# Layer-0 edge phase: the location and index copies move from ScalarE to GpSimd, and ScalarE gets an early Exp

A Trainium2 kernel in raw Bass, reviewed for correctness before it was run.

## The reference

~~~python
import numpy as np
import jax
import jax.numpy as jnp
def _softmax(x, axis=-1):
    return jax.nn.softmax(x, axis=axis)
def _gelu(x):
    return jax.nn.gelu(x, approximate=True)
def _silu(x):
    return jax.nn.silu(x)
def _sigmoid(x):
    return jax.nn.sigmoid(x)
def _layernorm(x, axis=-1, eps=1e-05):
    m = jnp.mean(x, axis=axis, keepdims=True)
    v = jnp.var(x, axis=axis, keepdims=True)
    return (x - m) / jnp.sqrt(v + eps)
def _scatter_add(tgt, idx, src, axis=0):
    return tgt.at[idx].add(src)
def _segment_sum(src, seg, n):
    return jax.ops.segment_sum(src, seg, n)
kernel_name = 'mk_gnn_preln_d4_gnn_r8_8381df'
def setup_inputs(seed: int=0):
    np.random.seed(seed)
    _w = jnp.asarray
    def _rec_inputs():
        import jax
        import jax.numpy as jnp
        _gk = jax.random.key(seed)
        x = -0.000202 + 1 * jax.random.normal(jax.random.fold_in(_gk, 1), (6250, 128), jnp.float32)
        _s = jax.random.randint(jax.random.fold_in(_gk, 2), (100000,), 0, 6250, jnp.int32)
        _d = jax.random.randint(jax.random.fold_in(_gk, 3), (100000,), 0, 6250, jnp.int32)
        _loop = jnp.arange(6250, dtype=jnp.int32)
        src = jnp.concatenate([_s, _d, _loop])
        dst = jnp.concatenate([_d, _s, _loop])
        _o = jnp.argsort(dst, stable=True)
        src = src[_o]
        dst = dst[_o]
        edge_attr_128 = -8.16379e-05 + 0.999858 * jax.random.normal(jax.random.fold_in(_gk, 11), (206250, 128), jnp.float32)
        return (x, src, dst, edge_attr_128)
    x, src, dst, edge_attr_128 = _rec_inputs()
    def _L0_gnn_setup():
        import jax, jax.numpy as jnp
        import numpy as np
        N_NODES = 6250
        N_EDGES = 100000
        DIM = 128
        key = jax.random.key(seed)
        k1, k2, k3, k4, k5, k6 = jax.random.split(key, 6)
        x = jax.random.normal(k1, (N_NODES, DIM), dtype=jnp.float32)
        edge_index = jax.random.randint(k2, (2, N_EDGES), 0, N_NODES, dtype=jnp.int64)
        W_w = jax.random.normal(k3, (DIM, DIM), dtype=jnp.float32) * (1.0 / np.sqrt(DIM))
        W_b = jax.random.normal(k4, (DIM,), dtype=jnp.float32) * 0.01
        a_w = jax.random.normal(k5, (2 * DIM, 1), dtype=jnp.float32) * (1.0 / np.sqrt(2 * DIM))
        a_b = jax.random.normal(k6, (1,), dtype=jnp.float32) * 0.01
        return {'x': x, 'edge_index': edge_index, 'W_w': W_w, 'W_b': W_b, 'a_w': a_w, 'a_b': a_b}
    _L0_gnn_all = _L0_gnn_setup()
    _L0_gnn_in = {k: v for k, v in _L0_gnn_all.items() if k in ('W_w', 'W_b', 'a_w', 'a_b')}
    del _L0_gnn_all
    def _L1_gnn_setup():
        import jax, jax.numpy as jnp
        import numpy as np
        N = 6250
        E = 100000
        D = 128
        H = 128
        LN_EPS = 1e-05
        def _layer_norm(x, gamma, beta):
            mu = jnp.mean(x, axis=-1, keepdims=True)
            var = jnp.mean(jnp.square(x - mu), axis=-1, keepdims=True)
            return (x - mu) * jax.lax.rsqrt(var + LN_EPS) * gamma + beta
        key = jax.random.key(seed)
        ks = jax.random.split(key, 9)
        s_d = 1.0 / np.sqrt(D)
        s_h = 1.0 / np.sqrt(H)
        return {'node_embeddings': jax.random.normal(ks[0], (N, D), dtype=jnp.float32), 'edge_embeddings': jax.random.normal(ks[1], (E, D), dtype=jnp.float32), 'edge_index_list': jax.random.randint(ks[2], (2, E), 0, N, dtype=jnp.int64), 'ln_gamma': jnp.ones((D,), dtype=jnp.float32), 'ln_beta': jnp.zeros((D,), dtype=jnp.float32), 'phi_w1': jax.random.normal(ks[3], (D, H), dtype=jnp.float32) * s_d, 'phi_b1': jnp.zeros((H,), dtype=jnp.float32), 'phi_w2': jax.random.normal(ks[4], (H, D), dtype=jnp.float32) * s_h, 'phi_b2': jnp.zeros((D,), dtype=jnp.float32), 'theta_w': jax.random.normal(ks[5], (D, D), dtype=jnp.float32) * s_d, 'theta_b': jnp.zeros((D,), dtype=jnp.float32)}
    _L1_gnn_all = _L1_gnn_setup()
    _L1_gnn_in = {k: v for k, v in _L1_gnn_all.items() if k in ('ln_gamma', 'ln_beta', 'phi_w1', 'phi_b1', 'phi_w2', 'phi_b2', 'theta_w', 'theta_b')}
    del _L1_gnn_all
    def _L2_gnn_setup():
        import jax, jax.numpy as jnp
        import numpy as np
        N = 12500
        E = 100000
        D = 128
        OUT = 128
        key = jax.random.key(seed)
        k = jax.random.split(key, 6)
        x = jax.random.normal(k[0], (N, D), dtype=jnp.float32)
        edge_index = jax.random.randint(k[1], (2, E), 0, N, dtype=jnp.int64)
        Wl = jax.random.normal(k[2], (D, OUT), dtype=jnp.float32) / np.sqrt(D)
        bl = jax.random.normal(k[3], (OUT,), dtype=jnp.float32) * 0.01
        Wr = jax.random.normal(k[4], (D, OUT), dtype=jnp.float32) / np.sqrt(D)
        br = jax.random.normal(k[5], (OUT,), dtype=jnp.float32) * 0.01
        return {'x': x, 'edge_index': edge_index, 'Wl': Wl, 'bl': bl, 'Wr': Wr, 'br': br}
    _L2_gnn_all = _L2_gnn_setup()
    _L2_gnn_in = {k: v for k, v in _L2_gnn_all.items() if k in ('Wl', 'bl', 'Wr', 'br')}
    del _L2_gnn_all
    def _L3_gnn_setup():
        import jax, jax.numpy as jnp
        import numpy as np
        N = 6250
        E = 100000
        IN = 128
        OUT = 32
        H = 4
        NEG_SLOPE = 0.2
        key = jax.random.key(seed)
        k1, k2, k3, k4, k5 = jax.random.split(key, 5)
        x = jax.random.normal(k1, (N, IN), dtype=jnp.float32)
        edge_index = jax.random.randint(k2, (2, E), 0, N, dtype=jnp.int32)
        W = jax.random.normal(k3, (H * OUT, IN), dtype=jnp.float32) * (1.0 / np.sqrt(IN))
        att_src = jax.random.normal(k4, (1, H, OUT), dtype=jnp.float32) * (1.0 / np.sqrt(OUT))
        att_dst = jax.random.normal(k5, (1, H, OUT), dtype=jnp.float32) * (1.0 / np.sqrt(OUT))
        bias = jnp.zeros((H * OUT,), dtype=jnp.float32)
        return {'x': x, 'edge_index': edge_index, 'W': W, 'att_src': att_src, 'att_dst': att_dst, 'bias': bias}
    _L3_gnn_all = _L3_gnn_setup()
    _L3_gnn_in = {k: v for k, v in _L3_gnn_all.items() if k in ('W', 'att_src', 'att_dst', 'bias')}
    del _L3_gnn_all
    return {'x': x, 'src': src, 'dst': dst, 'edge_attr_128': edge_attr_128, 'L0_gnn_W_w': _L0_gnn_in['W_w'], 'L0_gnn_W_b': _L0_gnn_in['W_b'], 'L0_gnn_a_w': _L0_gnn_in['a_w'], 'L0_gnn_a_b': _L0_gnn_in['a_b'], 'L1_gnn_ln_gamma': _L1_gnn_in['ln_gamma'], 'L1_gnn_ln_beta': _L1_gnn_in['ln_beta'], 'L1_gnn_phi_w1': _L1_gnn_in['phi_w1'], 'L1_gnn_phi_b1': _L1_gnn_in['phi_b1'], 'L1_gnn_phi_w2': _L1_gnn_in['phi_w2'], 'L1_gnn_phi_b2': _L1_gnn_in['phi_b2'], 'L1_gnn_theta_w': _L1_gnn_in['theta_w'], 'L1_gnn_theta_b': _L1_gnn_in['theta_b'], 'L2_gnn_Wl': _L2_gnn_in['Wl'], 'L2_gnn_bl': _L2_gnn_in['bl'], 'L2_gnn_Wr': _L2_gnn_in['Wr'], 'L2_gnn_br': _L2_gnn_in['br'], 'L3_gnn_W': _L3_gnn_in['W'], 'L3_gnn_att_src': _L3_gnn_in['att_src'], 'L3_gnn_att_dst': _L3_gnn_in['att_dst'], 'L3_gnn_bias': _L3_gnn_in['bias']}
def reference(x, src, dst, edge_attr_128, L0_gnn_W_w, L0_gnn_W_b, L0_gnn_a_w, L0_gnn_a_b, L1_gnn_ln_gamma, L1_gnn_ln_beta, L1_gnn_phi_w1, L1_gnn_phi_b1, L1_gnn_phi_w2, L1_gnn_phi_b2, L1_gnn_theta_w, L1_gnn_theta_b, L2_gnn_Wl, L2_gnn_bl, L2_gnn_Wr, L2_gnn_br, L3_gnn_W, L3_gnn_att_src, L3_gnn_att_dst, L3_gnn_bias):
    import jax
    import jax.numpy as jnp
    def _L0_gnn_ref(x, edge_index, W_w, W_b, a_w, a_b):
        import jax, jax.numpy as jnp
        import numpy as np
        N_NODES = 6250
        N_EDGES = 100000
        DIM = 128
        h = x @ W_w + W_b
        row, col = (edge_index[0], edge_index[1])
        a_src, a_dst = (a_w[:DIM], a_w[DIM:])
        e = h[row] @ a_src + h[col] @ a_dst + a_b
        e = jax.nn.leaky_relu(e, negative_slope=0.01)
        attention = jax.nn.softmax(e, axis=0)
        msg = attention * h[col]
        out = jax.ops.segment_sum(msg, row, num_segments=N_NODES)
        return out
    def _L1_gnn_ref(node_embeddings, edge_embeddings, edge_index_list, ln_gamma, ln_beta, phi_w1, phi_b1, phi_w2, phi_b2, theta_w, theta_b):
        import jax, jax.numpy as jnp
        import numpy as np
        N = 6250
        E = 100000
        D = 128
        H = 128
        LN_EPS = 1e-05
        def _layer_norm(x, gamma, beta):
            mu = jnp.mean(x, axis=-1, keepdims=True)
            var = jnp.mean(jnp.square(x - mu), axis=-1, keepdims=True)
            return (x - mu) * jax.lax.rsqrt(var + LN_EPS) * gamma + beta
        silu = jax.nn.silu
        x = _layer_norm(node_embeddings, ln_gamma, ln_beta)
        center = edge_index_list[0]
        neigh = edge_index_list[1]
        x_c = x[center]
        x_n = x[neigh]
        s = edge_embeddings + x_c + x_n
        h = silu(s) @ phi_w1 + phi_b1
        theta_edge = silu(h) @ phi_w2 + phi_b2
        edge_msg = x_n * theta_edge
        agg = jax.ops.segment_sum(edge_msg, center, num_segments=N)
        out = silu(x + agg) @ theta_w + theta_b
        return out
    def _L2_gnn_ref(x, edge_index, Wl, bl, Wr, br):
        import jax, jax.numpy as jnp
        import numpy as np
        N = 12500
        E = 100000
        D = 128
        OUT = 128
        n = x.shape[0]
        tgt = edge_index[0]
        nbr = edge_index[1]
        agg_sum = jax.ops.segment_sum(x[nbr], tgt, num_segments=n)
        deg = jax.ops.segment_sum(jnp.ones((edge_index.shape[1],), x.dtype), tgt, num_segments=n)
        agg = agg_sum / jnp.maximum(deg, 1.0)[:, None]
        out = jax.nn.relu(x @ Wl + bl + agg @ Wr + br)
        norm = jnp.linalg.norm(out, axis=1, keepdims=True) + 1e-06
        return out / norm
    def _L3_gnn_ref(x, edge_index, W, att_src, att_dst, bias):
        import jax, jax.numpy as jnp
        import numpy as np
        N = 6250
        E = 100000
        IN = 128
        OUT = 32
        H = 4
        NEG_SLOPE = 0.2
        loop = jnp.arange(N, dtype=edge_index.dtype)
        src = jnp.concatenate([edge_index[0], loop])
        dst = jnp.concatenate([edge_index[1], loop])
        h = (x @ W.T).reshape(N, H, OUT)
        a_src = (h * att_src).sum(-1)
        a_dst = (h * att_dst).sum(-1)
        alpha = a_src[src] + a_dst[dst]
        alpha = jax.nn.leaky_relu(alpha, NEG_SLOPE)
        amax = jax.ops.segment_max(alpha, dst, num_segments=N)
        ex = jnp.exp(alpha - amax[dst])
        denom = jax.ops.segment_sum(ex, dst, num_segments=N)
        w = ex / denom[dst]
        msg = h[src] * w[:, :, None]
        out = jax.ops.segment_sum(msg, dst, num_segments=N)
        return out.reshape(N, H * OUT) + bias
    edge_index = jnp.stack([src, dst])
    h = jnp.maximum(_layernorm(x, axis=-1), 0.0)
    x = x + _L0_gnn_ref(h, edge_index, L0_gnn_W_w, L0_gnn_W_b, L0_gnn_a_w, L0_gnn_a_b)
    h = jnp.maximum(_layernorm(x, axis=-1), 0.0)
    x = x + _L1_gnn_ref(h, edge_attr_128, edge_index, L1_gnn_ln_gamma, L1_gnn_ln_beta, L1_gnn_phi_w1, L1_gnn_phi_b1, L1_gnn_phi_w2, L1_gnn_phi_b2, L1_gnn_theta_w, L1_gnn_theta_b)
    h = jnp.maximum(_layernorm(x, axis=-1), 0.0)
    x = x + _L2_gnn_ref(h, edge_index, L2_gnn_Wl, L2_gnn_bl, L2_gnn_Wr, L2_gnn_br)
    h = jnp.maximum(_layernorm(x, axis=-1), 0.0)
    x = x + _L3_gnn_ref(h, edge_index, L3_gnn_W, L3_gnn_att_src, L3_gnn_att_dst, L3_gnn_bias)
    return x
_drawn_inputs = setup_inputs
def setup_inputs(seed=0):
    import zlib
    import numpy as np
    out = dict(_drawn_inputs(seed))
    spreads = {'L1_gnn_ln_gamma': (1.0, 0.2),
     'L1_gnn_ln_beta': (0.0, 0.1),
     'L1_gnn_phi_b1': (0.0, 0.1),
     'L1_gnn_phi_b2': (0.0, 0.1),
     'L1_gnn_theta_b': (0.0, 0.351),
     'L3_gnn_bias': (0.0, 0.354)}
    factors = {'L0_gnn_W_w': 8.0,
     'L0_gnn_W_b': 8.0,
     'L0_gnn_a_w': 8.0,
     'L2_gnn_Wl': 3.646,
     'L2_gnn_bl': 8.0,
     'L2_gnn_Wr': 5.027,
     'L2_gnn_br': 8.0,
     'L3_gnn_att_src': 4.364,
     'L3_gnn_att_dst': 8.0}
    for name, (base, spread) in spreads.items():
        noise = np.random.default_rng([zlib.crc32(name.encode()), seed]).standard_normal(out[name].shape)
        drawn = base * np.exp(spread * noise) if base else spread * noise
        out[name] = jnp.asarray(drawn.astype(out[name].dtype))
    for name, factor in factors.items():
        out[name] = (out[name] * factor).astype(out[name].dtype)
    return out
~~~

## The kernel before

This version passed the check below.

Parts that the change does not touch are left out, as marked.

~~~python
import concourse.bass as bass
from concourse import mybir
from contextlib import ExitStack
F32 = mybir.dt.float32
I32 = mybir.dt.int32
BF16 = mybir.dt.bfloat16
ALU = mybir.AluOpType
ACT = mybir.ActivationFunctionType
AX = mybir.AxisListType
ENG = mybir.EngineType
P = 128
N, E, D = 6250, 206250, 128
HEADS, HEAD_DIM = 4, 32
NB = -(-N // P)
NP = NB * P
LAST = N - (NB - 1) * P
DUMMY = NP - 1
HALF = 16
PAIRS = HALF // 2
ET = 1616
E_LAST = E - (P - 1) * ET
NPAIR = -(-((E + NB * (2 * P - 1)) // (2 * P)) // (2 * PAIRS)) * 2 * PAIRS
NT = 2 * NPAIR
NH = NT // HALF
NTX = NT + 4 * HALF
SLOTS = NT * P
W = 132
ROW = D + W
NPX = NTX // 2
QC = NPX // P
UNUSED = NPX - -(-E // (2 * P))
NFILL = NB + UNUSED
NTR = 2 * (NPAIR + UNUSED + NB)
NBLK = NB + 1
EMPTY_DST = NB * P
FAR = -1.0e6
NEG = -1.0e30
BIG = 2.0 ** 100
FENCE = -2.0 ** 126
BY_PAIR = 2 * P + 1
IG = 16
NMEET = 4896
JR = 40
NJ = JR * P
TPP = NTX // P
XW = D + 2
assert NMEET % (3 * IG) == 0 and NMEET >= NTX + (NB - 1) * NB + (IG - 1) * NB and NJ >= NMEET + 2 * IG and NTX % P == 0 and QC * 2 == TPP
LN_EPS = 1e-5
assert (P * ET - E) <= HALF * P and NH % 2 == 0 and NPX % P == 0 and ET * P >= E + 2 * P
BLOCK_RANGE = "block numbers are clamped to 0..NB-1 where they are made"
# ... lines 51 to 54 left out
class PhaseSemaphores:
    def __init__(self, nc):
        self.nc, self.taken = nc, []
    def __call__(self):
        self.taken.append(self.nc.alloc_semaphore(fresh("sem")))
# ... lines 60 to 81 left out
def gnn_kernel(nc, ins, out):
    es = ExitStack()
    sb = lambda shape, dt=F32: es.enter_context(nc.sbuf_tensor(fresh("buf"), shape, dt))
    dram = lambda name, shape, dt=F32: nc.dram_tensor(name, shape, dt).ap()
# ... lines 86 to 104 left out
    with es:
# ... lines 106 to 119 left out
        with nc.sbuf_tensor([1, NPX], I32) as runs, nc.sbuf_tensor([1, 1], I32) as unsorted:
            with nc.sbuf_tensor([P, 3, ET], I32) as ends:
# ... lines 122 to 124 left out
        with nc.sbuf_tensor([P, NB, W], F32) as agg:
# ... lines 126 to 128 left out
        with nc.sbuf_tensor([P, NB, 3, D], BF16) as tab3, nc.sbuf_tensor([P, NPX], F32) as keep:
            l1_nodes(nc, c, ins, qtab[0:1, :], table1, tab3, keep, loc_by_src)
            l1_edges(nc, c, ins, blk_a, table1, rows, tab3, keep, loc_by_src, running)
        with nc.sbuf_tensor([P, NB, W], F32) as agg:
            c["agg"] = agg
            l1_finish(nc, c, ins, table1, running, last_pairs)
            with nc.sbuf_tensor([P, 2, NJ], BF16) as ends_of, nc.sbuf_tensor([1, NJ], I32) as dst_blk, nc.sbuf_tensor([1, NJ // IG], I32) as src_blk:
                l2_lists(nc, c, qtab, tile_rows, starts, meet_rows, ends_of, dst_blk, src_blk)
                with nc.sbuf_tensor([P, NB, 3, XW], BF16) as parts:
# ... lines 138 to 140 left out
        with nc.sbuf_tensor([P, NB, 2 * HEADS], F32) as seg:
            with nc.sbuf_tensor([P, NTX], F32) as final, nc.sbuf_tensor([P, NPX], F32) as fence, nc.sbuf_tensor([P, NPX, HEADS], F32) as adst:
# ... lines 143 to 147 left out
def constants_phase(nc, ins, c):
    x_sb, ident = c["x"], c["ident"]
    with nc.semaphore() as made, nc.semaphore() as loaded, nc.semaphore() as pool_chain, nc.Block() as block:
# ... lines 151 to 179 left out
def rank_phase(nc, c, ins, ends, blk_a, blk_b, last_pairs, last_pairs_b, runs, unsorted, rows, listed, by_loc, no_by_loc, ordered, qtab):
    es = ExitStack()
    sb = lambda shape, dt=F32: es.enter_context(nc.sbuf_tensor(fresh("buf"), shape, dt))
    sem = PhaseSemaphores(nc)
    es.callback(sem.give_back)
    G, BY_ACT = HALF // 2, NBLK // 2
    ones = c["ones"]
    with es:
# ... lines 188 to 202 left out
        ps = es.enter_context(nc.psum_tensor(fresh("psum"), [P, 3, 512], F32))
        psP = es.enter_context(nc.psum_tensor(fresh("psum"), [P, 4, 512], F32))
        marked, placed, place_zero = (sem() for _ in range(3))
        BANK = ET // 4
# ... lines 207 to 211 left out
        with nc.Block() as block:
# ... lines 213 to 239 left out
            def _(act):
# ... lines 241 to 250 left out
                for k in range(3):
                    act.wait_ge(answered, k + 1)
                    nc.scalar.copy(flat(sums[:]), ps[:, 2, 0:2 * P]).then_inc(given, 1)
            @block.gpsimd
            def _(pool):
# ... lines 256 to 403 left out
            def _(pe):
                def prefix(k):
                    pe.wait_ge(counted, k + 1)
                    nc.tensor.matmul(ps[:, 0, 0:NBLK], below[:], cnt[:], start=True, stop=True)
                    nc.tensor.matmul(ps[:, 1, 0:NBLK], ones[:], cnt[:], start=True, stop=True).then_inc(prefixed, 1)
                pe.wait_ge(consts, 1)
                prefix(0)
# ... lines 411 to 422 left out
                pe.wait_ge(counted_falls, 1)
                nc.tensor.matmul(ps[:, 2, 0:1], ones[:], falls[:], start=True, stop=True).then_inc(fell, 1)
                prefix(1)
                for k in range(3):
# ... lines 427 to 429 left out
                    nc.tensor.matmul(ps[:, 2, 0:P], below[:], held[:], start=True, stop=True)
                    nc.tensor.matmul(ps[:, 2, P:2 * P], ones[:], held[:], start=True, stop=True).then_inc(answered, 1)
            @block.vector
            def _(dve):
# ... lines 434 to 449 left out
                def count_sources(n):
                    STEP = 5
# ... lines 452 to 550 left out
def spread_phase(nc, ins, c, negm, blk_b, runs, unsorted, rows, listed, ordered, qtab, lists, loc_rows, fences, a_parts):
    es = ExitStack()
    sb = lambda shape, dt=F32: es.enter_context(nc.sbuf_tensor(fresh("buf"), shape, dt))
# ... lines 554 to 556 left out
    WT, G = D + 2, HALF // 2
    SCORE = D + D + 1
    assert NH % R == 0 and R * HALF <= 2 * NB and G * NB <= 512 and PAIRS == 8
    with es:
# ... lines 561 to 572 left out
        psT = es.enter_context(nc.psum_tensor(fresh("psum"), [P, 2, G * P], BF16))
        psX = es.enter_context(nc.psum_tensor(fresh("psum"), [P, 2, 512], F32))
        psS = es.enter_context(nc.psum_tensor(fresh("psum"), [P, 2, 512], F32))
        psM = es.enter_context(nc.psum_tensor(fresh("psum"), [P, 512], F32))
# ... lines 577 to 583 left out
        PLACE, SCORED = 17, 6
        NI = NH // R
# ... lines 586 to 593 left out
        with nc.Block() as block:
# ... lines 595 to 632 left out
            def _(pool):
                nc.gpsimd.iota(slot[:], [[1, 2]], base=0, channel_multiplier=2, allow_small_or_imprecise_dtypes=True)
                nc.gpsimd.iota(numbers[:], [[P, NB]], base=0, channel_multiplier=0, allow_small_or_imprecise_dtypes=True)
                nc.gpsimd.iota(dump[:], [[1, R * HALF]], base=2 * (NPAIR + UNUSED), channel_multiplier=NTR, allow_small_or_imprecise_dtypes=True).then_inc(consts, 1)
                with pool.Fori(0, NH // R) as i:
                    for h in range(R):
# ... lines 639 to 648 left out
            def _(act):
                def keep_dst(n, g):
                    act.wait_ge(dst_turned, 2 * n + (g + 5))
                    act.wait_ge(expanded, 8 * n + (4 * g + 4))
                    nc.scalar.copy(dstT[:, g, :], psT[:, 0, :]).then_inc(dst_kept, 1)
                def keep_src(n, g):
                    act.wait_ge(src_turned, 2 * n + (g + 5))
                    act.wait_ge(scored, 2 * n + (g + 1))
                    nc.scalar.copy(srcT[:, g, :], psT[:, 1, :]).then_inc(src_kept, 1)
                def evacuate(n, h, x):
                    act.wait_ge(expanded, 8 * n + (x + 9))
                    nc.scalar.copy(st[:, h, 2 * x:2 * x + 2, D:D + WT], psX[:, x % 2, 0:2 * WT].rearrange("p (t k) -> p t k", t=2)).then_inc(evacuated, 1)
                act.sem_inc(evacuated, 2)
                act.sem_inc(dst_kept, 1)
# ... lines 663 to 674 left out
                for g in range(QC):
                    act.wait_ge(loc_turned, g + 1)
                    nc.scalar.copy(loc_row[:, g].rearrange("p s k -> p (s k)"), psX[:, g % 2, 0:2 * P]).then_inc(loc_kept, 1)
                for g in range(QC):
                    act.wait_ge(final_turned, g + 1)
                    nc.scalar.copy(pairs_of(final_at, g), psS[:, g % 2, 0:2 * P].rearrange("p (s k) -> p s k", s=2)).then_inc(final_kept, 1)
            @block.tensor
            def _(pe):
# ... lines 683 to 736 left out
                pe.wait_ge(max_known, 1)
                nc.tensor.matmul(psM[:, P:P + 1], c["ones"][0:1, :], top1[:], start=True, stop=True).then_inc(max_spread, 1)
                pe.wait_ge(fenced, 1)
                for g in range(QC):
# ... lines 741 to 837 left out
def load_order_by_dst(nc, qtab, lists, idx, loc, final, fence):
    with (nc.sbuf_tensor([P, NPX], I32) as pair_blk, nc.semaphore() as loaded, nc.semaphore() as dve_chain, nc.Block() as block):
        @block.sync
        def _(sp):
            sp.dma_start(pair_blk[:], qtab[1:2, :].broadcast_to([P, NPX])).then_inc(loaded, 16)
            sp.dma_start(idx[:], lists[:, 0:NTX]).then_inc(loaded, 16)
            sp.dma_start(loc[:].bitcast(I32), lists[:, NTX:2 * NTX]).then_inc(loaded, 16)
            sp.dma_start(final[:].bitcast(I32), lists[:, 2 * NTX:3 * NTX]).then_inc(loaded, 16)
            sp.wait_ge(loaded, 64)
# ... lines 847 to 853 left out
KB = 7
assert NB % KB == 0
GB = 4
GROUPS = [(first, min(GB, NB - first)) for first in range(0, NB, GB)]
# ... lines 858 to 880 left out
class NodeProduct:
    def __init__(self, es, nc, sb, sem, terms):
        self.terms = terms
        self.hT = sb([P, 2, terms, GB * P])
        self.psT = es.enter_context(nc.psum_tensor(fresh("psum"), [P, 2, terms, 512], F32))
        self.psO = es.enter_context(nc.psum_tensor(fresh("psum"), [P, 2, 512], F32))
# ... lines 887 to 921 left out
def l0_nodes(nc, c, ins, a_src, a_parts, ends):
    es = ExitStack()
    sb = lambda shape, dt=F32: es.enter_context(nc.sbuf_tensor(fresh("buf"), shape, dt))
    sem = lambda: es.enter_context(nc.semaphore(fresh("sem")))
# ... lines 926 to 980 left out
                nc.vector.tensor_reduce(tab[:, :, D + 1:D + 2], tmp[:], AX.X, ALU.add)
                ch.link(nc.vector.tensor_copy(a_parts[:, :, 0:1], a_src[:]))
                ch.link(nc.vector.tensor_tensor(rest[:], a_src[:], a_parts[:, :, 0:1], ALU.subtract))
                ch.link(nc.vector.tensor_copy(a_parts[:, :, 1:2], rest[:]))
                ch.link(nc.vector.tensor_tensor(rest[:], rest[:], a_parts[:, :, 1:2], ALU.subtract))
                ch.link(nc.vector.tensor_copy(a_parts[:, :, 2:3], rest[:]))
def half_of(i, h, ahead=0, R=2):
    return i * (R * HALF) + (h + ahead) * HALF
def compared(nc, c, oh, locs, count):
    return nc.vector.tensor_tensor(oh, bc(c["iota"][:].unsqueeze(1), [P, count, P]), bc(locs.unsqueeze(2), [P, count, P]), ALU.is_equal)
def onehot(nc, c, oh, tile0):
    for t in range(HALF):
        last = nc.vector.tensor_scalar(oh[:, t, :], c["iota"][:], c["loc"][:, bass.ds(tile0 + t, 1)], None, ALU.is_equal)
    return last
def gather_half(nc, pool, table, stage, rows, sem, used):
    for t in range(HALF):
        nc.gpsimd.indirect_dma_start(rows[:, t, 0:used], None, table, bass.IndirectOffsetOnAxis(ap=stage[:, t:t + 1], axis=0)).then_inc(sem, 16)
def pair_blocks(nc, engine, blk, i, h, ahead=0, R=2):
    return nc.values_load_multi_w_load_instructions(
        blk[0:1, bass.ds(i * (R * PAIRS) + (h + ahead) * PAIRS, PAIRS)], engines=[engine], min_val=0, max_val=NB - 1,
        skip_runtime_bounds_check_because=BLOCK_RANGE)[1]
def sum_pairs(nc, ps, oh, rows, width):
    for q in range(PAIRS):
        for s in range(2):
            last = nc.tensor.matmul(ps[:, q // 3, (q % 3) * W:(q % 3) * W + width], oh[:, 2 * q + s, :], rows[:, 2 * q + s, 0:width],
                                    start=(s == 0), stop=(s == 1))
    return last
def add_pairs(nc, dve, agg, ps, blocks, width, added, i, h, R=2):
    for q in range(PAIRS):
        dve.wait_ge(added, i * (R * PAIRS) + (h * PAIRS + q + 1))
        a = flat(agg[:, bass.ds(blocks[q], 1), 0:width])
        nc.vector.tensor_tensor(a, a, ps[:, q // 3, (q % 3) * W:(q % 3) * W + width], ALU.add).then_inc(added, 1)
def turn_onehot(nc, c, oh, psT, sg):
    for t in range(4):
        last = nc.tensor.transpose(psT[:, sg % 2, t * P:(t + 1) * P], oh[:, 4 * sg + t, :], c["ident"][:])
    return last
def l0_edges(nc, c, blk, negm, stored):
    es = ExitStack()
    sb = lambda shape, dt=F32: es.enter_context(nc.sbuf_tensor(fresh("buf"), shape, dt))
    sem = PhaseSemaphores(nc)
    es.callback(sem.give_back)
    agg, R = c["agg"], 4
    assert NH % R == 0 and NT + R * HALF <= NTX
    with es:
        rows, oh, p = sb([P, R, HALF, W]), sb([P, 2, PAIRS, P, 2]), sb([P, 2, HALF])
        iota, locs = sb([P, P, 2], BF16), sb([P, 2, HALF], BF16)
        psA = es.enter_context(nc.psum_tensor(fresh("psum"), [P, 2, 3, 512], F32))
        cleared, numbered, saved, weights, weighed, picked, hot, partly, summed, added = (sem() for _ in range(10))
        got = [sem() for _ in range(R)]
        by_tile = stored.rearrange("(p t) c -> p t c", p=P)
        NI = NH // R
        with nc.Block() as block:
            @block.sync
            def _(sp):
                for s in range(R):
                    sp.dma_start(rows[:, s], by_tile[:, s * HALF:(s + 1) * HALF, D:ROW]).then_inc(got[s], 16)
                with sp.Fori(0, NI) as i:
                    for s in range(R):
                        sp.wait_ge(summed, R * i + (s + 1))
                        sp.wait_ge(saved, R * i + (s + 1))
                        sp.dma_start(rows[:, s], by_tile[:, bass.ds(i * (R * HALF) + (s + R) * HALF, HALF), D:ROW]).then_inc(got[s], 16)
                for s in range(R):
                    sp.wait_ge(got[s], 16 * NI + 16)
            @block.scalar
            def _(act):
                with act.Fori(0, NI) as i:
                    for s in range(R):
                        n = R * i + s
                        act.wait_ge(got[s], 16 * i + 16)
                        nc.scalar.activation(p[:, s % 2, :], rows[:, s, :, D + 1:D + 2].rearrange("p t o -> p (t o)"), ACT.Exp, bias=negm).then_inc(weights, 1)
                        tiles = bass.ds(i * (R * HALF) + s * HALF, HALF)
                        nc.scalar.copy(c["loc"][:, tiles].unsqueeze(2), rows[:, s, :, W - 2:W - 1])
                        nc.scalar.copy(c["idx"][:, tiles].unsqueeze(2), rows[:, s, :, W - 1:W].bitcast(I32)).then_inc(saved, 1)
                        act.wait_ge(weights, n + 1)
                        for t in range(HALF):
                            last = nc.scalar.activation(rows[:, s, t, 0:D + 1], rows[:, s, t, 0:D + 1], ACT.Copy, scale=p[:, s % 2, t:t + 1])
                        last.then_inc(weighed, 1)
            @block.tensor
            def _(pe):
                with pe.Fori(0, NI) as i:
                    for s in range(R):
                        n = R * i + s
                        pe.wait_ge(weighed, n + 1)
                        pe.wait_ge(hot, n + 1)
                        pe.wait_ge(added, PAIRS * n + 1)
                        for q in range(PAIRS):
                            for k in range(2):
                                t = 2 * q + k
                                last = nc.tensor.matmul(psA[:, s % 2, q // 3, (q % 3) * W:(q % 3) * W + D + 1], oh[:, s % 2, q, :, k], rows[:, s, t, 0:D + 1],
                                                        start=(k == 0), stop=(k == 1))
                            if q == 2:
                                last.then_inc(partly, 1)
                        last.then_inc(summed, 1)
            @block.vector
            def _(dve):
                def weigh(n, s, i):
                    dve.wait_ge(got[s], 16 * i + 16)
                    nc.vector.tensor_copy(locs[:, s % 2, :].unsqueeze(2), rows[:, s, :, W - 2:W - 1]).then_inc(picked, 1)
                    if not isinstance(n, int) or n >= 2:
                        dve.wait_ge(summed, n - 1)
                    dve.wait_ge(picked, n + 1)
                    nc.vector.tensor_tensor(oh[:, s % 2], bc(iota[:].unsqueeze(1), [P, PAIRS, P, 2]),
                                            bc(locs[:, s % 2, :].rearrange("p (a t) -> p a t", t=2).unsqueeze(2), [P, PAIRS, P, 2]), ALU.is_equal).then_inc(hot, 1)
                def add(n, s, i):
                    blocks = pair_blocks(nc, ENG.DVE, blk, i, s, 0, R)
                    dve.wait_ge(partly, n + 1)
                    for q in range(PAIRS):
                        if q == 3:
                            dve.wait_ge(summed, n + 1)
                        dve.wait_ge(added, PAIRS * n + (PAIRS + q + 1))
                        a = flat(agg[:, bass.ds(blocks[q], 1), 0:D + 1])
                        nc.vector.tensor_tensor(a, a, psA[:, s % 2, q // 3, (q % 3) * W:(q % 3) * W + D + 1], ALU.add).then_inc(added, 1)
                nc.vector.tensor_copy(iota[:], bc(c["iota"][:].unsqueeze(2), [P, P, 2])).then_inc(numbered, 1)
                dve.wait_ge(numbered, 1)
                dve.sem_inc(added, PAIRS)
                nc.vector.memset(agg[:], 0.0).then_inc(added, 1)
                weigh(0, 0, 0)
                weigh(1, 1, 0)
# ... lines 1099 to 1111 left out
def l0_finish(nc, c):
    agg, x = c["agg"], c["x"]
    es = ExitStack()
    sb = lambda shape, dt=F32: es.enter_context(nc.sbuf_tensor(fresh("buf"), shape, dt))
    sem = lambda: es.enter_context(nc.semaphore(fresh("sem")))
    with es:
        z, zi = sb([P, 1]), sb([P, 1])
        ps = es.enter_context(nc.psum_tensor(fresh("psum"), [P, 512], F32))
        dve_chain, zed, total = sem(), sem(), sem()
        with nc.Block() as block:
            @block.tensor
            def _(pe):
                pe.wait_ge(zed, 1)
                nc.tensor.matmul(ps[:, 0:1], c["ones"][:], z[:], start=True, stop=True).then_inc(total, 1)
            @block.vector
            def _(dve):
# ... lines 1128 to 1132 left out
def store_phase(nc, x_sb, out):
    with nc.semaphore() as stored, nc.Block() as block:
# ... lines 1135 to 1139 left out
def l1_nodes(nc, c, ins, blk_rows, table1, tab3, keep, loc_by_src):
    es = ExitStack()
    sb = lambda shape, dt=F32: es.enter_context(nc.sbuf_tensor(fresh("buf"), shape, dt))
    sem = lambda: es.enter_context(nc.semaphore(fresh("sem")))
    f = c["tab"][:, :, 0:D]
    pairs_of = lambda g: c["loc"][:, g * 2 * P:(g + 1) * 2 * P].rearrange("p (q s) -> p s q", s=2)
    with es:
        tmp, gb, own, again = sb([P, NB, D]), sb([P, 2, D]), NodeStats(sb, sem), NodeStats(sb, sem)
        pair_blk, loc_row = sb([P, NPX], I32), sb([P, QC, 2, P], BF16)
        psL = es.enter_context(nc.psum_tensor(fresh("psum"), [P, 2, 512], F32))
        loaded, blocks_in, dve_chain, tabled, stored, loc_turned, loc_kept, high, low_left, middle = (sem() for _ in range(10))
        own_done, rectified, again_done, normed = (sem() for _ in range(4))
        with nc.Block() as block:
# ... lines 1153 to 1171 left out
            def _(act):
# ... lines 1173 to 1184 left out
                for g in range(QC):
                    act.wait_ge(loc_turned, g + 1)
                    nc.scalar.copy(loc_row[:, g].rearrange("p s k -> p (s k)"), psL[:, g % 2, 0:2 * P]).then_inc(loc_kept, 1)
                for first, count in GROUPS:
                    act.wait_ge(tabled, first // GB + 1)
                    nc.scalar.copy(tab3[:, first:first + count, 0, :], f[:, first:first + count]).then_inc(high, 1)
                for first, count in GROUPS:
                    act.wait_ge(low_left, first // GB + 1)
                    nc.scalar.copy(tab3[:, first:first + count, 1, :], tmp[:, first:first + count]).then_inc(middle, 1)
            @block.vector
            def _(dve):
# ... lines 1196 to 1223 left out
TG = 4
BODY = 8
NG = NT // TG
NI = NG // BODY
PG = TG // 2
PB = BODY * PG
assert NG % BODY == 0 and HALF == 4 * TG
def l1_edges(nc, c, ins, blk, table1, stored, tab3, keep, loc_by_src, running):
    es = ExitStack()
    sb = lambda shape, dt=F32: es.enter_context(nc.sbuf_tensor(fresh("buf"), shape, dt))
# ... lines 1234 to 1236 left out
    G = TG * P
# ... lines 1238 to 1241 left out
    with es:
# ... lines 1243 to 1247 left out
        psS = es.enter_context(nc.psum_tensor(fresh("psum"), [P, 2, 512], F32))
        psH = es.enter_context(nc.psum_tensor(fresh("psum"), [P, 1, 512], F32))
        psT = es.enter_context(nc.psum_tensor(fresh("psum"), [P, 2, 512], F32))
        psA = es.enter_context(nc.psum_tensor(fresh("psum"), [P, 2, 512], F32))
# ... lines 1252 to 1255 left out
        SELF = 6
        S_PS, H_PS, THETA, BIASED, SUMMED, ADDED, HALFWAY, KEEP = SELF - 1, SELF, SELF - 2, SELF - 2, SELF - 1, SELF, SELF - 1, 2
# ... lines 1258 to 1267 left out
        with nc.Block() as block:
            @block.sync
            def _(sp):
                def edges_of(half, h):
                    sp.dma_start(ea[:, 4 * h:4 * h + 4].rearrange("p g t d -> p (g t) d"), by_tile[:, bass.ds(half * HALF, HALF), 0:D]).then_inc(edges_got[h], 16)
                def locs_of(half, h):
                    sp.dma_start(locs[:, h], loc_by_src[bass.ds(half * PAIRS, PAIRS), :].rearrange("(o q) k -> o (q k)", o=1).broadcast_to([P, HALF * P])).then_inc(loc_got[h], 16)
                sp.sem_inc(edges_got[1], 16)
                sp.sem_inc(kept[0], 32)
# ... lines 1277 to 1296 left out
                for h in range(2):
                    sp.wait_ge(edges_got[h], 16 * NI + 16 + 16 * h)
                    sp.wait_ge(loc_got[h], 16 * NI + 16)
                    sp.wait_ge(kept[h], 16 * NI + 32)
            @block.gpsimd
            def _(pool):
                def gather(i, j, again):
# ... lines 1304 to 1308 left out
                    for t in range(TG):
                        at = 4 * (j % 4) + t
                        nc.gpsimd.indirect_dma_start(xn[:, j, t, :], None, table1, bass.IndirectOffsetOnAxis(ap=stage[:, j // 4, at:at + 1], axis=0)).then_inc(got[j], 16)
                nc.gpsimd.iota(number[:], [[1, 1]], base=0, channel_multiplier=1, allow_small_or_imprecise_dtypes=True).then_inc(numbered, 1)
                for j in range(BODY):
                    gather(0, j, False)
# ... lines 1315 to 1384 left out
            def _(dve):
                held = {}
                def step(i, j):
# ... lines 1388 to 1403 left out
                    if j % 4 == 3 and inside(i, j, 5):
                        h = g5 // 4
                        dve.wait_ge(loc_got[h], half_at)
                        dve.wait_ge(s_ps, at)
                        nc.vector.tensor_scalar(turned[:, h, :], locs[:, h, :], number[:], None, ALU.is_equal).then_inc(turned_hot, 1)
                    if inside(i, j, 4):
                        if g4 % 4 == 0:
                            dve.wait_ge(edges_got[g4 // 4], half_at)
                        dve.wait_ge(got[g4], rows_at)
                        nc.vector.tensor_tensor(ea[:, g4], ea[:, g4], xn[:, g4], ALU.add).then_inc(partial, 1)
                    if j % 4 == 3 and inside(i, j, 4) and inside(i, j, 9):
                        h = g4 // 4
                        nc.vector.tensor_copy(stage[:, h], c["idx"][:, bass.ds(BODY * TG * i + TG * (j + 1) + 2 * HALF, HALF)]).then_inc(staged, 1)
                    if j % 4 == 1 and inside(i, j, 7):
                        h = (j + 7) // 4 % 2
                        nc.vector.tensor_copy(loc_st[:, h], c["loc"][:, bass.ds(BODY * TG * i + TG * (j + 7), HALF)]).then_inc(loc_staged, 4)
                    if j % 4 == 1 and inside(i, j, 3):
                        h = (j + 3) // 4 % 2
# ... lines 1422 to 1447 left out
                for h in range(2):
                    nc.vector.tensor_copy(stage[:, h], c["idx"][:, h * HALF:(h + 1) * HALF]).then_inc(staged, 1)
                nc.vector.tensor_copy(loc_st[:, 0], c["loc"][:, 0:HALF]).then_inc(loc_staged, 4)
                nc.vector.memset(ring[:, PB - 1, :], 0.0).then_inc(cleared, 1)
                dve.wait_ge(loaded, 64)
# ... lines 1453 to 1455 left out
def l1_finish(nc, c, ins, table1, running, last_pairs):
    es = ExitStack()
    sb = lambda shape, dt=F32: es.enter_context(nc.sbuf_tensor(fresh("buf"), shape, dt))
# ... lines 1459 to 1461 left out
    with es:
# ... lines 1463 to 1466 left out
        EARLY = 4
# ... lines 1468 to 1511 left out
def l2_lists(nc, c, qtab, tile_rows, starts, meet_rows, ends_of, dst_blk, src_blk):
    es = ExitStack()
    sb = lambda shape, dt=F32: es.enter_context(nc.sbuf_tensor(fresh("buf"), shape, dt))
    sem = PhaseSemaphores(nc)
    es.callback(sem.give_back)
    KG = 10
    assert JR % (2 * KG) == 0 and KG % 2 == 0
    with es:
# ... lines 1520 to 1532 left out
        psL = es.enter_context(nc.psum_tensor(fresh("psum"), [P, 2, 512], F32))
        psB = es.enter_context(nc.psum_tensor(fresh("psum"), [P, 512], F32))
# ... lines 1535 to 1539 left out
        with nc.Block() as block:
# ... lines 1541 to 1557 left out
            def _(pool):
# ... lines 1559 to 1573 left out
                for k in range(JR):
                    nc.gpsimd.indirect_dma_start(gath(k).rearrange("p k e -> p (k e)"), None, tile_rows, bass.IndirectOffsetOnAxis(ap=tile_of[:, k:k + 1], axis=0)).then_inc(got[k // KG], 16)
            @block.scalar
            def _(act):
                for g in range(QC):
                    act.wait_ge(turned, g + 1)
                    nc.scalar.copy(rows[:, 2 * g:2 * g + 2, :].rearrange("p s k -> p (s k)"), psL[:, g % 2, :]).then_inc(kept, 1)
                for k in range(JR // 2):
                    act.wait_ge(columns, k + 1)
# ... lines 1583 to 1616 left out
            def _(dve):
                ch = Chain(dve, dve_chain)
                nc.vector.tensor_copy(idxf[:], c["idx"][:]).then_inc(floated, 1)
                ch.link(nc.vector.memset(fence3[:], 0.0))
                nc.vector.memset(fence3[:, :, 0:1], -1.0e9)
# ... lines 1622 to 1683 left out
                for g in range(JR // KG):
                    dve.wait_ge(got[g], 16 * KG)
                    part = gath(g * KG, KG)[:, :, 0:P]
                    nc.vector.tensor_tensor(part, part, bc(lift_of[:, g * KG:(g + 1) * KG].unsqueeze(2), [P, KG, P]), ALU.subtract).then_inc(lowered, 1)
def l2_nodes(nc, c, parts):
    es = ExitStack()
    sb = lambda shape, dt=F32: es.enter_context(nc.sbuf_tensor(fresh("buf"), shape, dt))
    sem = lambda: es.enter_context(nc.semaphore(fresh("sem")))
# ... lines 1692 to 1694 left out
    with es:
        st, rest = NodeStats(sb, sem), sb([P, NB, D])
        dve_chain, stats, raised, left, lowered = (sem() for _ in range(5))
        with nc.Block() as block:
            @block.scalar
            def _(act):
# ... lines 1701 to 1706 left out
                for g, (first, count) in enumerate(GROUPS):
                    act.wait_ge(left, g + 1)
                    nc.scalar.copy(middle[:, first:first + count], rest[:, first:first + count]).then_inc(lowered, 1)
            @block.vector
            def _(dve):
# ... lines 1712 to 1728 left out
def l2_edges(nc, c, ends_of, dst_blk, src_blk, parts):
    es = ExitStack()
    sb = lambda shape, dt=F32: es.enter_context(nc.sbuf_tensor(fresh("buf"), shape, dt))
# ... lines 1732 to 1734 left out
    U, H, R = IG, IG // 2, 3
    with es:
# ... lines 1737 to 1739 left out
        psM = es.enter_context(nc.psum_tensor(fresh("psum"), [P, 2, H, P], F32))
        psO = es.enter_context(nc.psum_tensor(fresh("psum"), [P, R, 512], F32))
        numbered, hot, built, moved, summed, joined, added = (sem() for _ in range(7))
        with nc.Block() as block:
            @block.scalar
            def _(act):
                act.sem_inc(moved, 2)
                with act.Fori(0, NMEET // (R * U)) as i:
                    for h in range(2 * R):
                        g = 2 * R * i + h
                        act.wait_ge(built, g + 1)
                        act.wait_ge(summed, g + 1)
                        nc.scalar.copy(meets[:, h % 2].rearrange("p a k -> p (a k)"), psM[:, h % 2].rearrange("p a k -> p (a k)")).then_inc(moved, 1)
            @block.tensor
            def _(pe):
# ... lines 1755 to 1782 left out
            def _(dve):
# ... lines 1784 to 1790 left out
                nc.vector.memset(agg[:], 0.0).then_inc(added, 1)
                nc.vector.tensor_copy(iota[:], bc(c["iota"][:].unsqueeze(2), [P, P, 2])).then_inc(numbered, 1)
                dve.wait_ge(numbered, 1)
                hot_of(0, slice(0, U))
# ... lines 1795 to 1809 left out
def l2_finish(nc, c, ins):
    es = ExitStack()
    sb = lambda shape, dt=F32: es.enter_context(nc.sbuf_tensor(fresh("buf"), shape, dt))
    sem = lambda: es.enter_context(nc.semaphore(fresh("sem")))
# ... lines 1814 to 1857 left out
SLOPE = 0.2
HW = HEAD_DIM + 1
# ... lines 1860 to 1866 left out
def l3_nodes(nc, c, ins, seg, adst, blk_rows):
    es = ExitStack()
    sb = lambda shape, dt=F32: es.enter_context(nc.sbuf_tensor(fresh("buf"), shape, dt))
    sem = lambda: es.enter_context(nc.semaphore(fresh("sem")))
    tab = c["tab"]
    with es:
        tmp, st, m, hs = sb([P, NB, D]), NodeStats(sb, sem), NodeProduct(es, nc, sb, sem, 1), sb([P, 2, GB, D])
        w, wT, att, low = sb([D, D]), sb([D, D]), sb([P, 2, D]), sb([1, W])
        psW = es.enter_context(nc.psum_tensor(fresh("psum"), [P, 512], F32))
        psD = es.enter_context(nc.psum_tensor(fresh("psum"), [P, 2, 512], F32))
# ... lines 1877 to 1879 left out
        NC_ = NPX // 2
        with nc.Block() as block:
# ... lines 1882 to 1893 left out
            def _(pool):
                nc.gpsimd.iota(number[:], [[1, 1]], base=0, channel_multiplier=1, allow_small_or_imprecise_dtypes=True).then_inc(numbered, 1)
                pool.wait_ge(numbered, 1)
                pool.wait_ge(blocks_in, 16)
# ... lines 1898 to 1901 left out
            def _(act):
# ... lines 1903 to 1912 left out
                for k in range(HEADS):
                    nc.scalar.copy(score_rows[:, k, :], psW[0:NB, k * P:(k + 1) * P]).then_inc(score_kept, 1)
                for k in range(HEADS):
                    for half in range(2):
                        act.wait_ge(spread_out, 2 * k + half + 1)
                        nc.scalar.copy(adst[:, half * NC_:(half + 1) * NC_, k:k + 1].rearrange("p q o -> p (q o)"), psD[:, half, 0:NC_]).then_inc(spread_kept, 1)
            @block.tensor
            def _(pe):
# ... lines 1921 to 1958 left out
WR = W + HEADS
def l3_edges(nc, c, adst, final, fence, loc_rows, fences, running3):
    es = ExitStack()
    sb = lambda shape, dt=F32: es.enter_context(nc.sbuf_tensor(fresh("buf"), shape, dt))
    sem = PhaseSemaphores(nc)
    es.callback(sem.give_back)
    S, R = 2 * HEADS, 4
    K = PAIRS * HEADS
    SEL = HEADS + 1
    assert NH % R == 0 and (NH + R) * PAIRS <= NPX
    with es:
# ... lines 1970 to 1977 left out
        psA = es.enter_context(nc.psum_tensor(fresh("psum"), [P, 3, 512], F32))
        psE_ = es.enter_context(nc.psum_tensor(fresh("psum"), [P, 512], F32))
        psS_ = es.enter_context(nc.psum_tensor(fresh("psum"), [P, 512], F32))
        psP = es.enter_context(nc.psum_tensor(fresh("psum"), [P, 512], F32))
        psB = es.enter_context(nc.psum_tensor(fresh("psum"), [P, 512], F32))
        psV = es.enter_context(nc.psum_tensor(fresh("psum"), [P, 512], F32))
# ... lines 1984 to 1993 left out
        C = 3
# ... lines 1995 to 2009 left out
        with nc.Block() as block:
            @block.sync
            def _(sp):
                def loc_of(half, s):
                    sp.dma_start(locs[:, s % 2], loc_rows[bass.ds(half * PAIRS, PAIRS), :].rearrange("(o q) k -> o (q k)", o=1).broadcast_to([P, HALF * P])).then_inc(loc_got[s], 16)
                def marks_of(half, s):
                    sp.dma_start(marks[:, s], fences[bass.ds(half * PAIRS, PAIRS), :].unsqueeze(1).broadcast_to([PAIRS, HEADS, BY_PAIR])).then_inc(mark_got[s], 16)
# ... lines 2017 to 2043 left out
            def _(pool):
                nc.gpsimd.iota(number[:], [[1, 1]], base=0, channel_multiplier=1, allow_small_or_imprecise_dtypes=True).then_inc(numbered, 1)
                for h in range(R):
                    pool.wait_ge(staged, h + 1)
# ... lines 2048 to 2056 left out
            def _(act):
                def step(i, h):
                    at = at_half(act, i, h)
                    if inside(i, h, 0):
                        act.wait_ge(zed, at)
                        act.wait_ge(added[PAIRS - 1], at)
                        nc.scalar.activation(share.rearrange("p t h o -> p t (h o)"), z[:], ACT.Exp).then_inc(weights, 1)
                        nc.scalar.activation(scores_of(rows[:, h]), z[:], ACT.Exp).then_inc(columns, 1)
                    if inside(i, h, 2):
                        b = h % 2
                        nc.scalar.copy(new[:, b, :, 0:HEADS], adst[:, bass.ds(R * PAIRS * i + PAIRS * (h + 2), PAIRS), :]).then_inc(had, 1)
                    if inside(i, h, 0) and inside(i, h, R):
                        act.wait_ge(got[h], 256 * i + 256)
                        nc.scalar.copy(stage[:, h], c["idx"][:, bass.ds(R * HALF * i + HALF * (h + R), HALF)]).then_inc(staged, 1)
                        nc.scalar.copy(loc_st[:, h], c["loc"][:, bass.ds(R * HALF * i + HALF * (h + R), HALF)]).then_inc(loc_staged, 1)
                    if inside(i, h, 1):
                        c1 = (h + 1) % 2
                        act.wait_ge(kept[(h + 3) % R], 16 * i + (48 if h == 3 else 32))
                        act.wait_ge(falls, at)
                        nc.scalar.copy(ring[:, PAIRS * c1:PAIRS * c1 + PAIRS, W:].rearrange("p q k -> p k q"), run[:, c1, :, 1:])
                        nc.scalar.activation(factor[:, c1].rearrange("p q k -> p k q"), fall[:, c1], ACT.Exp).then_inc(factors, 1)
                    if inside(i, h, 2):
                        act.wait_ge(tops_turned, at)
                        nc.scalar.copy(sel[:, b, :, 0:HEADS].rearrange("p (q s) k -> p s q k", s=2), psB[:, 0:2 * K].rearrange("p (s q k) -> p s q k", s=2, k=HEADS))
                        nc.scalar.copy(sel[:, b, :, HEADS:SEL], final[:, bass.ds(R * HALF * i + HALF * (h + 2), HALF)].unsqueeze(2)).then_inc(selected, 1)
                lead(act, factors, 1)
                lead(act, weights, 1)
# ... lines 2084 to 2086 left out
                for s in range(R):
                    nc.scalar.copy(stage[:, s], c["idx"][:, s * HALF:(s + 1) * HALF]).then_inc(staged, 1)
                    nc.scalar.copy(loc_st[:, s], c["loc"][:, s * HALF:(s + 1) * HALF]).then_inc(loc_staged, 1)
                act.wait_ge(blanked, 1)
                over_bodies(act, step, -2)
# ... lines 2092 to 2137 left out
            def _(dve):
# ... lines 2139 to 2163 left out
                def step(i, h):
# ... lines 2165 to 2197 left out
                    if inside(i, h, 2):
                        dve.wait_ge(got[s], rows_at)
                        nc.vector.tensor_copy(packed[:, h % 2].rearrange("p s (q k) -> p s q k", k=HEADS),
                                              scores_of(rows[:, s]).rearrange("p (q s) k -> p s q k", s=2)).then_inc(packs, 1)
# ... lines 2202 to 2236 left out
def l3_finish(nc, c, ins, seg, running3, last_pairs):
    x, tab = c["x"], c["tab"]
    es = ExitStack()
    sb = lambda shape, dt=F32: es.enter_context(nc.sbuf_tensor(fresh("buf"), shape, dt))
    sem = lambda: es.enter_context(nc.semaphore(fresh("sem")))
    with es:
# ... lines 2243 to 2246 left out
        EARLY = 4 * KB
# ... lines 2248 to 2291 left out
_INS = ["x", "src", "dst", "edge_attr_128", "L0_gnn_W_w", "L0_gnn_W_b", "L0_gnn_a_w", "L0_gnn_a_b", "L1_gnn_ln_gamma",
# ... lines 2293 to 2295 left out
def kernel(**inputs):
# ... lines 2297 to 2301 left out
    for name in _INS:
        a = np.ascontiguousarray(inputs[name])
        arrays[f"in_{name}"] = a
        aps[name] = nc.dram_tensor(f"in_{name}", a.shape, mybir.dt.from_np(a.dtype), kind="ExternalInput").ap()
    out = nc.dram_tensor("out_x", (N, D), F32, kind="ExternalOutput").ap()
# ... lines 2307 to 2310 left out
~~~

## The change

The layer-0 edge loop is paced by ScalarE, which takes the exponential, scales 16 rows per half and also copies two columns of every arriving half into `c["loc"]` and `c["idx"]`. The change gives those two copies to GpSimd, idle in this phase, in its own loop that waits on the same arrivals and raises the same `saved` semaphore. ScalarE also runs one throwaway Exp before its loop, so that the activation table is loaded while the first rows are still in flight.

~~~diff
--- before.py
+++ after.py
@@ -1022,9 +1022,9 @@
     agg, R = c["agg"], 4
     assert NH % R == 0 and NT + R * HALF <= NTX
     with es:
         rows, oh, p = sb([P, R, HALF, W]), sb([P, 2, PAIRS, P, 2]), sb([P, 2, HALF])
-        iota, locs = sb([P, P, 2], BF16), sb([P, 2, HALF], BF16)
+        iota, locs, one = sb([P, P, 2], BF16), sb([P, 2, HALF], BF16), sb([P, 1])
         psA = es.enter_context(nc.psum_tensor(fresh("psum"), [P, 2, 3, 512], F32))
         cleared, numbered, saved, weights, weighed, picked, hot, partly, summed, added = (sem() for _ in range(10))
         got = [sem() for _ in range(R)]
         by_tile = stored.rearrange("(p t) c -> p t c", p=P)
@@ -1040,18 +1040,24 @@
                         sp.wait_ge(saved, R * i + (s + 1))
                         sp.dma_start(rows[:, s], by_tile[:, bass.ds(i * (R * HALF) + (s + R) * HALF, HALF), D:ROW]).then_inc(got[s], 16)
                 for s in range(R):
                     sp.wait_ge(got[s], 16 * NI + 16)
+            @block.gpsimd
+            def _(pool):
+                with pool.Fori(0, NI) as i:
+                    for s in range(R):
+                        tiles = bass.ds(i * (R * HALF) + s * HALF, HALF)
+                        pool.wait_ge(got[s], 16 * i + 16)
+                        nc.gpsimd.tensor_copy(c["loc"][:, tiles].unsqueeze(2), rows[:, s, :, W - 2:W - 1])
+                        nc.gpsimd.tensor_copy(c["idx"][:, tiles].unsqueeze(2), rows[:, s, :, W - 1:W].bitcast(I32)).then_inc(saved, 1)
             @block.scalar
             def _(act):
+                nc.scalar.activation(one[:], c["ones"][:, 0:1], ACT.Exp)
                 with act.Fori(0, NI) as i:
                     for s in range(R):
                         n = R * i + s
                         act.wait_ge(got[s], 16 * i + 16)
                         nc.scalar.activation(p[:, s % 2, :], rows[:, s, :, D + 1:D + 2].rearrange("p t o -> p (t o)"), ACT.Exp, bias=negm).then_inc(weights, 1)
-                        tiles = bass.ds(i * (R * HALF) + s * HALF, HALF)
-                        nc.scalar.copy(c["loc"][:, tiles].unsqueeze(2), rows[:, s, :, W - 2:W - 1])
-                        nc.scalar.copy(c["idx"][:, tiles].unsqueeze(2), rows[:, s, :, W - 1:W].bitcast(I32)).then_inc(saved, 1)
                         act.wait_ge(weights, n + 1)
                         for t in range(HALF):
                             last = nc.scalar.activation(rows[:, s, t, 0:D + 1], rows[:, s, t, 0:D + 1], ACT.Copy, scale=p[:, s % 2, t:t + 1])
                         last.then_inc(weighed, 1)
~~~

## The check

The check is the build for the chip, then a run in the instruction-level simulator with its race detector on. The run must end, and the outputs must be finite and agree with the reference within bounds. The ways it can end:

A. it passes
B. a data race: two accesses to the same memory (SBUF, PSUM or DRAM) that nothing orders, a PSUM bank conflict among them
C. a semaphore race: a wait that different increments can meet, or an increment or clear that is not ordered with a wait and can change what the wait sees
D. deadlock or hang: instructions wait on each other for ever, whether the build finds the cycle, the simulator stops, or the run times out
E. NaN or inf turns up in an output or on the way
F. wrong values: finite, but they differ from the reference by more than the check allows
G. a read of memory that was never written or still holds another tile's data, or an access out of bounds
H. the build refuses the kernel: no space, an operand or instruction that the hardware rules do not allow, or a check of the builder such as low-precision accumulation
I. the chip stops the program with an error

## The review, before the run

Sizes: NPAIR = 864, NT = 1728, NTX = 1792, NH = 108. With R = 4, NI = 27.

**Reuse of `rows[:, s]`.** The SP load rewrites all 132 columns of a slot. It waits `summed >= R*i+s+1` and `saved >= R*i+s+1`.
- GpSimd's reads of columns 130 and 131 come before its `saved` increment.
- ScalarE's reads and writes come before `weighed`, which PE awaits before `summed`.
- DVE's read of column 130 comes before `picked`, then `hot`, then `summed`.

Removing ScalarE from `saved` therefore loses no edge.

**First GpSimd copy has no increment.** Only the `idx` copy carries `then_inc(saved, 1)`. The Trainium skill's GPSIMD Engine Reference says that consecutive Pool instructions are no barrier between cores. It also says that each core starts the next instruction only after its own share, and that completion needs all eight cores. Completion of the second copy therefore covers the first.

The passing version already relies on this: three `iota` calls in `spread_phase` share one `then_inc(consts, 1)`. Neither new copy reads what the other wrote, so there is no Pool-to-Pool read-after-write.

**Concurrent access to one slot.** ScalarE writes columns 0..128 in place (`0:D + 1`) and reads 129. GpSimd reads 130 and 131. The bytes are disjoint. DVE's `locs` copy already read column 130 beside ScalarE's writes under `got[s]` alone, and that passed. DVE and GpSimd both reading column 130 is harmless.

**`got[s]` counts.** The first load brings 16, and the load issued in trip i brings 16*(i+2). GpSimd waits `16*i+16`. The next load on that semaphore cannot be issued before `saved` for this (i, s), hence not before GpSimd's wait has passed. No later increment can satisfy an earlier wait. SP's last wait, 16*27+16 = 448, is unchanged.

**`saved` counts.** There is one increment per (i, s), 108 in all, from one engine in order. SP's last wait is for 108, so every save is known complete before SP leaves the block. Later phases that read `c["loc"]` and `c["idx"]` are in later blocks.

**Deadlock.** GpSimd waits only on arrivals, and the first four loads are unconditional. SP's extra dependence on GpSimd closes no cycle.

**Indices.** The largest slice starts at 26*64 + 48 = 1712 and ends at 1728, inside NTX. `tiles` uses the Pool loop's own `i`, and no use of `tiles` is left in the ScalarE body. Tiles 1728..1791 were not copied before either.

**Shapes and dtypes.** Both sides are [P, 16, 1]. `loc` is fp32 to fp32. `idx` is int32 to int32 through the same `bitcast(I32)`, with values far below 2^24, so conversion through fp32 would also be exact. No PSUM operand reaches GpSimd. Both columns are part of the loaded `D:ROW` range.

**Early Exp.** `one` is a [P, 1] buffer with one writer and no reader. `c["ones"]` is already used as a full matrix in matmuls, so its column is initialised; exp(1) is finite. Exp without a bias is already used in `l3_edges`. The buffer adds a few bytes per partition beside about 50 KiB for `rows` and `oh`.

**ScalarE order.** The Exp into `p` is still followed by `act.wait_ge(weights, n + 1)`. Reuse of `p[:, s % 2]` two steps later stays on one engine, behind that same wait in the step between, whose Exp comes after the 16 copies that read the old `p`.

**Contention.** DVE and GpSimd share an SBUF port pair, which the skill's SBUF page describes as an exclusive lock. This costs time, not correctness.

**Least trusted place.** The GpSimd copy writes through a register-held offset, `c["loc"][:, tiles].unsqueeze(2)`. The visible Pool code shows loops but no compute instruction with a dynamic slice. A restriction there would be a build refusal. A detector that gave no credit to Pool's in-order completion would report a race, but the `iota` pattern argues against that.

A 90%, B 3%, C 1%, D 1%, E 0.5%, F 1%, G 0.5%, H 2.5%, I 0.5%.

Forecast: A

## The result

The version passed the check. It also gave the right result on a Trainium2 chip.

## Which parts matter

Each of these was run through the same check:

- the change without its part at lines 1044 to 1046 (from `@block.scalar`) of the kernel before: deadlocked ("DeadlockException: Deadlock detected! / simulate(): machine quiescent with 7 timeline(s) still parked — deadlock: /   core 0 I-16250: parked on SemWait { wait: SyncWait { sync_type: semaphore, id: 117, ant_name: Some("sem_199"), wait_mode: sem_ge_reg, wait_value: None, wait_reg: Some("SP_tmp_6318") }, receive_overhead_ns: 0 }")
- the change without its part at lines 1051 to 1053 (from `tiles = bass.ds(i * (R * HALF) + s * HALF, HALF)`) of the kernel before: failed with a data race ("RaceCondition: Single-core race (core 0) / WRITE(buf_6) without proper synchronization with prior op WRITE(buf_6) which is Activation instruction #1442, but this WRITE is only synchronized with Activation instructions through #1439. / Prior Instruction I-6449 : ACT TensorCopy out=[dt.float32@buf_6_set:R[Activation_tmp_6454][[1792, 128], [1, 16]]] in=[dt.float32@buf_190_set+130:[[8448, 128], [132, 16]]] ")

## Why

The two runs with a part left out show that the handover has two halves, and the check rejects either half without the other. The new Pool loop must exist, and ScalarE's old copies must go.

**Somebody must raise `saved`.** In code order, SP issues four loads, enters its loop, waits on `summed`, then reaches `sp.wait_ge(saved, R * i + (s + 1))`. Only after that does it reload the slot. Further down, the only increment is now `.then_inc(saved, 1)` on GpSimd's `idx` copy.

The run without lines 1044 to 1046 drops the whole Pool block and the early Exp. ScalarE's copies are gone too, so no visible instruction raises `saved`. It deadlocked with SP parked on a `sem_ge_reg` wait. The message says `sem_199` and not `saved`, but a register wait by SP after the first loads fits this line.

**Exactly one writer, one increment per half.** NI = 27 and R = 4 give 108 halves. GpSimd raises `saved` once in each, and SP's last wait is for 4\*26 + 4 = 108.

The run that kept lines 1051 to 1053 had ScalarE and GpSimd both filling `c["loc"]`. It failed with a data race on `buf_6`. The printed prior write is an Activation `TensorCopy` of 16 elements per partition into rows of 1792 (NTX), read from offset 130 with step 132. That is the `loc` copy. `saved` would also have risen twice per half there, so SP's wait could have been met too early. The race is what the run reported.

**Reuse of `rows[:, s]`.** A reload rewrites columns 0 to 131. GpSimd reads columns 130 and 131 before its `saved` increment. ScalarE no longer takes part in `saved`, but its in-place scaling ends in `last.then_inc(weighed, 1)`. PE waits `pe.wait_ge(weighed, n + 1)` before the matmuls that raise `summed`. DVE's read of column 130 reaches `summed` through `picked` and `hot`. SP waits on both semaphores, so every reader is covered.

**Increment on the second copy only.** The `loc` copy raises nothing itself. It is covered because each Pool core takes its instructions in order, and the second copy completes only when all eight cores are done. Putting the increment on the `loc` copy would leave the `idx` read unordered with the reload (not run).

**Arrival counts.** `pool.wait_ge(got[s], 16 * i + 16)` matches the prologue load plus one reload per trip. The next reload needs this half's `saved`, so no later increment can meet this wait. A wait of `16 * i` would pass at once on trip 0 and could read rows that had not landed (not run).

**Disjoint bytes.** ScalarE writes `0:D + 1`, columns 0 to 128, while GpSimd reads 130 and 131. The pass with the race detector on agrees.

**Early Exp.** `one` has one writer and no reader in the printed code, so it cannot change a value. No run removes it alone, and nothing shows that it or the move to GpSimd saves time.

## On a chip

The version gave the right result on a Trainium2 chip, so its values are confirmed there for that run. Nothing printed says whether the simulator models the skew between GpSimd's eight cores, and the Trainium skill's GPSIMD Engine Reference says consecutive Pool instructions are no barrier between cores; here neither copy reads the other's output, which rests on the code. Any gain in speed is not shown.

## The review in hindsight

The forecast of A was right. The deciding step was tracing what `saved` had protected for ScalarE and finding the replacement: "`weighed`, which PE awaits before `summed`". With the count of 108 increments against a last wait for 108, that closed both the reload race and the hang.

The place named as least trusted was the GpSimd copy through a register-held offset, `c["loc"][:, tiles].unsqueeze(2)`. The build and the simulator accepted it, and the chip result was right, so the suspicion was fairly raised and is closed. The worry that the detector would give no credit to Pool's in-order completion is closed by the same pass.

The review found that no use of `tiles` was left in ScalarE's body. It did not spell out that leaving the old copies in would make two unordered writers of `c["loc"]`, which the second run with a part left out shows. That is an omission of explanation and no error.

## What to carry to other kernels

When work moves from one engine to another, check that its semaphore increment moves with it and that the number of increments still matches the waits. Left out, it parked the waiter for ever here; keeping the old copies beside the new ones gave a data race on their output. Then check the engine that lost the work: whatever it still reads or writes in the shared buffer needs another path to the wait that guards reuse. On GpSimd, one increment on the second of two independent copies over the same partitions served here; check whether any Pool instruction reads what another core just wrote, since such a read, among others, needs a wait or an explicit drain.
